# A change to a kernel

A Trainium2 kernel in Tile for eight cores. Each change is traced through the code before it is run; then its result is given, and at the end why.

## The inputs

From the reference program:

~~~python
kernel_name = 'mk_seq_postln_d1_jaxref_r2_3c4de4'
_drawn_inputs = setup_float32
def setup_float32(seed: int=0):
    np.random.seed(seed)
    _w = jnp.asarray
    def _L0_attn_setup():
        import jax, jax.numpy as jnp
        import numpy as np
        B, S, D_IN, D_H = (8, 1024, 512, 512)
        LR = 0.01
        key = jax.random.key(0)
        ks = jax.random.split(key, 6)
        return {'in_seq': jax.random.normal(ks[0], (B, S, D_IN), jnp.float32), 'theta_K': jax.random.normal(ks[1], (D_H, D_IN), jnp.float32) * 0.02, 'theta_V': jax.random.normal(ks[2], (D_H, D_IN), jnp.float32) * 0.02, 'theta_Q': jax.random.normal(ks[3], (D_H, D_IN), jnp.float32) * 0.02, 'W0': jax.random.normal(ks[4], (D_H, D_H), jnp.float32) * 0.02, 'b0': jnp.zeros((D_H,), jnp.float32)}
    _L0_attn_in = _L0_attn_setup()
    def _L0_ffn_setup():
        import jax, jax.numpy as jnp
        import numpy as np
        E = 8
        K = 2
        key = jax.random.key(0)
        ks = jax.random.split(key, 8)
        B, T, d = (4, 1024, 512)
        h = 4 * d // E
        s = 0.02
        X = jax.random.normal(ks[0], (B, T, d), jnp.float32)
        routing_W = jax.random.normal(ks[1], (E, d), jnp.float32) * s
        expert_bias = jnp.zeros((E,), jnp.float32)
        sW1 = jax.random.normal(ks[2], (d, h), jnp.float32) * s
        sb1 = jnp.zeros((h,), jnp.float32)
        sW2 = jax.random.normal(ks[3], (h, d), jnp.float32) * s
        sb2 = jnp.zeros((d,), jnp.float32)
        rW1 = jax.random.normal(ks[4], (E, d, h), jnp.float32) * s
        rb1 = jnp.zeros((E, h), jnp.float32)
        rW2 = jax.random.normal(ks[5], (E, h, d), jnp.float32) * s
        rb2 = jnp.zeros((E, d), jnp.float32)
        return dict(X=X, routing_W=routing_W, expert_bias=expert_bias, sW1=sW1, sb1=sb1, sW2=sW2, sb2=sb2, rW1=rW1, rb1=rb1, rW2=rW2, rb2=rb2)
    _L0_ffn_in = _L0_ffn_setup()
    _d = {'L0_attn_in_seq': _L0_attn_in['in_seq'], 'L0_attn_theta_K': _L0_attn_in['theta_K'], 'L0_attn_theta_V': _L0_attn_in['theta_V'], 'L0_attn_theta_Q': _L0_attn_in['theta_Q'], 'L0_attn_W0': _L0_attn_in['W0'], 'L0_attn_b0': _L0_attn_in['b0'], 'L0_ffn_routing_W': _L0_ffn_in['routing_W'], 'L0_ffn_expert_bias': _L0_ffn_in['expert_bias'], 'L0_ffn_sW1': _L0_ffn_in['sW1'], 'L0_ffn_sb1': _L0_ffn_in['sb1'], 'L0_ffn_sW2': _L0_ffn_in['sW2'], 'L0_ffn_sb2': _L0_ffn_in['sb2'], 'L0_ffn_rW1': _L0_ffn_in['rW1'], 'L0_ffn_rb1': _L0_ffn_in['rb1'], 'L0_ffn_rW2': _L0_ffn_in['rW2'], 'L0_ffn_rb2': _L0_ffn_in['rb2']}
    _x0 = _d['L0_attn_in_seq']
    _d['L0_attn_in_seq'] = jax.random.normal(jax.random.fold_in(jax.random.key(0), 1), (2, 4096, 512), dtype=_x0.dtype)
    del _x0
    return _d
def setup_float32(seed=0):
    import zlib
    import numpy as np
    out = dict(_drawn_inputs(seed))
    spreads = {'L0_attn_b0': (0.0, 0.1),
     'L0_ffn_expert_bias': (0.0, 0.1),
     'L0_ffn_sb1': (0.0, 0.506),
     'L0_ffn_sb2': (0.0, 0.1),
     'L0_ffn_rb1': (0.0, 0.324),
     'L0_ffn_rb2': (0.0, 0.1)}
    factors = {'L0_attn_theta_K': 3.154, 'L0_attn_theta_V': 3.217}
    for name, (base, spread) in spreads.items():
        noise = np.random.default_rng([zlib.crc32(name.encode()), seed]).standard_normal(out[name].shape)
        drawn = base * np.exp(spread * noise) if base else spread * noise
        out[name] = jnp.asarray(drawn.astype(out[name].dtype))
    for name, factor in factors.items():
        out[name] = (out[name] * factor).astype(out[name].dtype)
    return out
def setup_inputs():
    return {k: jnp.asarray(v).astype(jnp.bfloat16) for k, v in setup_float32(0).items()}
~~~

## The kernel

This version passes the check below.

~~~python
import concourse.bass as bass
import concourse.tile as tile
from concourse import mybir
from concourse.libnrt import PhysicalAddress, get_dma_mask_from_physical, logical_to_physical_core_id
BF = mybir.dt.bfloat16
F32 = mybir.dt.float32
U32 = mybir.dt.uint32
ALU = mybir.AluOpType
ACT = mybir.ActivationFunctionType
P = 128
NB = 8
T = NB * P
D = 512
KC = 4
H = 256
E = 8
BETA = 0.01 * 2.0 / D
EPS = 1e-5
GROUPS = [list(range(8))]
SF = KC * 513 + 8
AF = 2 * KC * P + P
def input_shard_spec():
    seg = ("core_b", "hbm")
    return {
        "L0_attn_in_seq": ("core_a", seg, None),
        "L0_attn_theta_V": (seg, None),
        "L0_attn_W0": (seg, None),
        "L0_attn_b0": (seg,),
    }
NARM = 512
def _target(arm, rank):
    lg = arm.logical - arm.logical % 8 + rank
    ph = logical_to_physical_core_id(lg, arm.node_id_4, trn_type="TRN2")
    return ph, PhysicalAddress.from_phys(ph, node_id=arm.node_id_4)
def _engines(arm, ph):
    return [e for e in range(16) if get_dma_mask_from_physical(arm.pa.phys, ph) >> e & 1]
def _mask(engines):
    return sum(1 << e for e in engines)
def kernel(tc, ins, outs):
    nc = tc.nc
    out = outs[0]
    mm = nc.tensor.matmul
    x_in = ins["L0_attn_in_seq"]
    NPIECE = 4
    BP = NB // NPIECE
    res_out = [nc.dram_tensor("res_all%d" % q, [7, BP, P, D], BF) for q in range(NPIECE)]
    flip = [0]
    def evac(dst, src, scale=None, bias=None):
        flip[0] ^= 1
        if flip[0]:
            if scale is None:
                nc.scalar.copy(dst, src)
            else:
                nc.scalar.activation(dst, src, ACT.Copy, scale=scale, bias=bias or 0.0)
        else:
            if scale is None:
                nc.vector.tensor_copy(dst, src)
            elif bias is None:
                nc.vector.tensor_scalar(dst, src, scale, None, op0=ALU.mult)
            else:
                nc.vector.tensor_scalar(dst, src, scale, bias, op0=ALU.mult, op1=ALU.add)
    import contextlib
    es = contextlib.ExitStack()
    with es:
        const = es.enter_context(tc.tile_pool(name="const", bufs=1))
        ps = es.enter_context(tc.tile_pool(name="ps", bufs=8, space=bass.MemoryType.PSUM))
        def pst(shape=(P, 512), dt=F32):
            return ps.tile(list(shape), dt, name="acc", tag="acc")
        xh = const.tile([P, NB, D + 1], BF, name="xh")
        x2 = const.tile([P, NB, D], BF, name="x2")
        x2T = const.tile([P, KC, T], BF, name="x2T")
        W1 = const.tile([P, 9, KC, H], BF, name="W1")
        W2 = const.tile([P, 9, 2, D], BF, name="W2")
        b1 = const.tile([P, 18], F32, name="b1")
        b2 = const.tile([16, D], BF, name="b2")
        rWT = const.tile([P, KC, E], BF, name="rWT")
        eb = const.tile([1, E], BF, name="eb")
        ident = const.tile([P, P], BF, name="ident")
        ones = const.tile([P, P], BF, name="ones")
        sAll = const.tile([P, 4, SF], BF, name="sAll")
        rcv = const.tile([P, 4, AF], BF, name="rcv")
        cc = es.enter_context(tc.collective(
            replica_groups=GROUPS, sems=2 + NPIECE,
            shared_outs=[sAll[:], rcv[:]] + [r[:, :, :, :] for r in res_out]))
        def to_group(dst_of, src_of, sem):
            for arm in tc.SwitchCoreId([mybir.EngineType.Pool], n=NARM):
                rank = arm.logical % 8
                tr = []
                for c in range(4):
                    ph, pa = _target(arm, rank - rank % 4 + c)
                    en = _engines(arm, ph)[c::4]
                    tr.append(bass.RemoteDMATransfer(
                        dma_engine_mask=_mask(en), srcs=[src_of(c)],
                        dsts=[bass.Dst(dst_of(rank % 4), rid=pa.rid, pnc=pa.pnc, write_sem=sem.sem)]))
                cc.remote_dma_fused(tr)
        wk = es.enter_context(tc.tile_pool(name="wk", bufs=2))
        at = tc.tile_pool(name="attn", bufs=1)
        ap_ = at.__enter__()
        thK = ap_.tile([P, KC, D], BF, name="thK")
        thQ = ap_.tile([P, KC, D], BF, name="thQ")
        thV = ap_.tile([P, D], BF, name="thV")
        W0 = ap_.tile([P, D], BF, name="W0")
        b0 = ap_.tile([1, P], BF, name="b0")
        nhalf = const.tile([P, 1], F32, name="nhalf")
        phalf = const.tile([P, 1, 1], F32, name="phalf")
        nc.gpsimd.memset(nhalf[:], -0.5)
        nc.gpsimd.memset(phalf[:], 0.5)
        xv = x_in[0].rearrange("(n p) d -> p n d", p=P)
        for i in range(NB):
            eng = nc.sync if i % 2 == 0 else nc.scalar
            eng.dma_start(out=xh[:, i, 0:D], in_=xv[:, i, :])
            if i == 1:
                nc.sync.dma_start(out=thK[:], in_=ins["L0_attn_theta_K"][:, :].rearrange("(c p) d -> p c d", p=P))
        nc.scalar.dma_start(out=thQ[:], in_=ins["L0_attn_theta_Q"][:, :].rearrange("(c p) d -> p c d", p=P))
        nc.sync.dma_start(out=thV[:], in_=ins["L0_attn_theta_V"][:, :])
        nc.sync.dma_start(out=W0[:], in_=ins["L0_attn_W0"][:, :])
        nc.sync.dma_start(out=b0[:], in_=ins["L0_attn_b0"][None, :])
        nc.gpsimd.memset(ones[:], 1.0)
        nc.gpsimd.memset(xh[:, :, D:D + 1], 1.0)
        nc.gpsimd.affine_select(out=ident[:], in_=ones[:], pattern=[[-1, P]], compare_op=ALU.is_equal,
                                fill=0.0, base=0, channel_multiplier=1)
        maskS = ap_.tile([P, P], F32, name="maskS")
        maskP = ap_.tile([P, P], F32, name="maskP")
        nc.gpsimd.memset(maskS[:], -BETA)
        nc.gpsimd.memset(maskP[:], BETA)
        nc.gpsimd.affine_select(out=maskS[:], in_=maskS[:], pattern=[[1, P]], compare_op=ALU.is_gt,
                                fill=0.0, base=0, channel_multiplier=-1)
        nc.gpsimd.affine_select(out=maskP[:], in_=maskP[:], pattern=[[1, P]], compare_op=ALU.is_ge,
                                fill=0.0, base=0, channel_multiplier=-1)
        def transpose_to(dst, srcs):
            t = pst((P, len(srcs), P), BF)
            for k, s in enumerate(srcs):
                nc.tensor.transpose(t[:, k, :], s, ident[:])
            evac(dst, t[:])
        xT = ap_.tile([P, KC, T], BF, name="xT")
        thKT = ap_.tile([P, KC, D], BF, name="thKT", tag="thT")
        for i in range(NB):
            transpose_to(xT[:, :, i * P:(i + 1) * P], [xh[:, i, k * P:(k + 1) * P] for k in range(KC)])
            if i == 1:
                for c in range(KC):
                    transpose_to(thKT[:, :, c * P:(c + 1) * P], [thK[:, c, k * P:(k + 1) * P] for k in range(KC)])
        KT = ap_.tile([P, KC, T], BF, name="KT")
        Kh = ap_.tile([P, NB, D + 1], BF, name="Kh", tag="Kh")
        nc.gpsimd.memset(Kh[:, :, D:D + 1], 1.0)
        for n in range(2):
            for m in range(KC):
                a = pst()
                for k in range(KC):
                    mm(a[:], lhsT=thKT[:, k, m * P:(m + 1) * P], rhs=xT[:, k, n * 512:(n + 1) * 512],
                       start=(k == 0), stop=(k == KC - 1))
                evac(KT[:, m, n * 512:(n + 1) * 512], a[:])
        AT = ap_.tile([P, 36 * P], BF, name="AT", tag="AT")
        def tri(t, j, t0, w):
            o = (NB * j - j * (j - 1) // 2) * P + t0 - j * P
            return t[:, o:o + w]
        def tri_scores(dst, lT, rT, scale, mask):
            for j in range(NB):
                t0 = j * P
                a = pst((P, P))
                for k in range(KC):
                    mm(a[:], lhsT=lT[:, k, t0:t0 + P], rhs=rT[:, k, t0:t0 + P], start=(k == 0), stop=(k == KC - 1))
                nc.vector.scalar_tensor_tensor(out=tri(dst, j, t0, P), in0=a[:], scalar=1.0, in1=mask[:],
                                               op0=ALU.add, op1=ALU.mult)
            for j in range(NB):
                t0 = (j + 1) * P
                while t0 < T:
                    w = min(512, T - t0)
                    a = pst((P, w))
                    for k in range(KC):
                        mm(a[:], lhsT=lT[:, k, j * P:(j + 1) * P], rhs=rT[:, k, t0:t0 + w],
                           start=(k == 0), stop=(k == KC - 1))
                    evac(tri(dst, j, t0, w), a[:], scale, scale)
                    t0 += w
        tri_scores(AT, KT, KT, -BETA, maskS)
        inv_p = tc.tile_pool(name="inv", bufs=2)
        inv = inv_p.__enter__()
        TT = None
        NT = inv.tile([P, NB, P], BF, name="NT", tag="NT")
        Nn = inv.tile([P, NB, P], BF, name="Nn", tag="Nn")
        TT = inv.tile([P, NB, P], BF, name="TT", tag="TT")
        for j in range(NB):
            nc.gpsimd.tensor_copy(NT[:, j, :], tri(AT, j, j * P, P))
            nc.vector.tensor_tensor(TT[:, j, :], tri(AT, j, j * P, P), ident[:], op=ALU.add)
        for h in range(2):
            transpose_to(Nn[:, 4 * h:4 * h + 4, :], [tri(AT, j, j * P, P) for j in range(4 * h, 4 * h + 4)])
        for lev in range(6):
            NT2 = inv.tile([P, NB, P], BF, name="NT2", tag="NT")
            Nn2 = inv.tile([P, NB, P], BF, name="Nn2", tag="Nn")
            TT2 = inv.tile([P, NB, P], BF, name="TT2", tag="TT")
            for h in range(2):
                js = range(4 * h, 4 * h + 4)
                a = pst((P, 4, P))
                for q, j in enumerate(js):
                    mm(a[:, q, :], lhsT=NT[:, j, :], rhs=Nn[:, j, :], start=True, stop=True)
                evac(Nn2[:, 4 * h:4 * h + 4, :], a[:])
                if lev < 5:
                    a = pst((P, 4, P))
                    for q, j in enumerate(js):
                        mm(a[:, q, :], lhsT=Nn[:, j, :], rhs=NT[:, j, :], start=True, stop=True)
                    evac(NT2[:, 4 * h:4 * h + 4, :], a[:])
            for h in range(2):
                js = range(4 * h, 4 * h + 4)
                a = pst((P, 4, P))
                for q, j in enumerate(js):
                    mm(a[:, q, :], lhsT=Nn2[:, j, :], rhs=TT[:, j, :], start=True, stop=True)
                nc.vector.tensor_tensor(TT2[:, 4 * h:4 * h + 4, :], a[:], TT[:, 4 * h:4 * h + 4, :], op=ALU.add)
            NT, Nn, TT = NT2, Nn2, TT2
        Zx = ap_.tile([P, NB, D + 1], BF, name="Zx")
        halves = [(0, 256), (256, 513)]
        for i in range(NB):
            for (c0, c1) in halves:
                if i == 0:
                    rhs = xh[:, 0, c0:c1]
                else:
                    a = pst((P, c1 - c0))
                    for j in range(i):
                        mm(a[:], lhsT=tri(AT, j, i * P, P), rhs=Zx[:, j, c0:c1], start=(j == 0), stop=(j == i - 1))
                    r = inv.tile([P, 257], BF, name="r", tag="r", bufs=4)
                    nc.vector.tensor_tensor(r[:, 0:c1 - c0], a[:], xh[:, i, c0:c1], op=ALU.add)
                    rhs = r[:, 0:c1 - c0]
                a2 = pst((P, c1 - c0))
                mm(a2[:], lhsT=TT[:, i, :], rhs=rhs, start=True, stop=True)
                nc.scalar.copy(Zx[:, i, c0:c1], a2[:])
        for i in range(NB):
            transpose_to(Kh[:, i, 0:D].rearrange("p (c q) -> p c q", c=KC),
                         [KT[:, k, i * P:(i + 1) * P] for k in range(KC)])
        sS = ap_.tile([P, SF], BF, name="sS")
        nc.gpsimd.memset(sS[:, KC * 513:], 0.0)
        for c in range(KC):
            for (c0, c1) in halves:
                a = pst((P, c1 - c0))
                for i in range(NB):
                    mm(a[:], lhsT=Zx[:, i, c * P:(c + 1) * P], rhs=Kh[:, i, c0:c1], start=(i == 0), stop=(i == NB - 1))
                evac(sS[:, c * 513 + c0:c * 513 + c1], a[:], BETA)
        a = pst((P, 8))
        for c in range(KC):
            for i in range(NB):
                mm(a[:, c:c + 1], lhsT=Kh[:, i, c * P:(c + 1) * P], rhs=Zx[:, i, D:D + 1], start=(i == 0), stop=(i == NB - 1))
        for i in range(NB):
            mm(a[:, 4:5], lhsT=ones[:], rhs=Zx[:, i, D:D + 1], start=(i == 0), stop=(i == NB - 1))
        nc.vector.tensor_scalar(sS[:, KC * 513:KC * 513 + 5], a[:, 0:5], BETA, None, op0=ALU.mult)
        to_group(lambda r: sAll[:, r, :], lambda c: sS[:], cc.sems[0])
        cc.wait_inc(cc.sems[0], 16, acquire=[sAll[:]])
        w0T = ap_.tile([P, KC, P], BF, name="w0T")
        thVT = ap_.tile([P, KC, P], BF, name="thVT")
        transpose_to(w0T[:], [W0[:, k * P:(k + 1) * P] for k in range(KC)])
        transpose_to(thVT[:], [thV[:, k * P:(k + 1) * P] for k in range(KC)])
        Est = ap_.tile([P, KC, P], F32, name="Est")
        Wst = ap_.tile([P, KC, P], F32, name="Wst")
        bst = ap_.tile([P, P], F32, name="bst")
        a = pst((P, KC, P))
        for c in range(KC):
            for k in range(KC):
                mm(a[:, c, :], lhsT=thK[:, k, c * P:(c + 1) * P], rhs=w0T[:, k, :], start=(k == 0), stop=(k == KC - 1))
        nc.vector.tensor_tensor(Est[:], thVT[:], a[:], op=ALU.subtract)
        nc.vector.tensor_copy(Wst[:], w0T[:])
        a = pst((P, P))
        mm(a[:], lhsT=ones[0:1, :], rhs=b0[:], start=True, stop=True)
        nc.vector.tensor_copy(bst[:], a[:])
        thQT = ap_.tile([P, KC, D], BF, name="thQT", tag="thT")
        for c in range(KC):
            transpose_to(thQT[:, :, c * P:(c + 1) * P], [thQ[:, c, k * P:(k + 1) * P] for k in range(KC)])
        QT = ap_.tile([P, KC, T], BF, name="QT")
        for n in range(2):
            for m in range(KC):
                a = pst()
                for k in range(KC):
                    mm(a[:], lhsT=thQT[:, k, m * P:(m + 1) * P], rhs=xT[:, k, n * 512:(n + 1) * 512],
                       start=(k == 0), stop=(k == KC - 1))
                evac(QT[:, m, n * 512:(n + 1) * 512], a[:])
        PT = ap_.tile([P, 36 * P], BF, name="PT")
        tri_scores(PT, KT, QT, BETA, maskP)
        sMy = sAll
        snd = ap_.tile([P, 4, AF], BF, name="snd", tag="Kh")
        for j in range(4):
            Wb = snd[:, j, 0:512].rearrange("p (c q) -> p c q", c=KC)
            Eb = snd[:, j, 512:1024].rearrange("p (c q) -> p c q", c=KC)
            nc.vector.tensor_copy(Eb, Est[:])
            nc.scalar.copy(Wb, Wst[:])
            nc.vector.tensor_copy(snd[:, j, 1024:1152], bst[:])
            if j < 3:
                a = pst((P, KC, P))
                for c in range(KC):
                    for k in range(KC):
                        mm(a[:, c, :], lhsT=sMy[:, j, k * 513 + c * P:k * 513 + (c + 1) * P], rhs=Eb[:, k, :],
                           start=(k == 0), stop=(k == KC - 1))
                ab = pst((P, P))
                for k in range(KC):
                    mm(ab[:], lhsT=sMy[:, j, k * 513 + 512:k * 513 + 513].to_broadcast([P, P]), rhs=Eb[:, k, :],
                       start=(k == 0), stop=(k == KC - 1))
                s1f = inv.tile([P, 8], F32, name="s1f", tag="s1f")
                nc.vector.tensor_scalar(s1f[:, 0:5], sMy[:, j, KC * 513:KC * 513 + 5], -1.0, None, op0=ALU.mult)
                Bm = inv.tile([P, KC, P], F32, name="Bm", tag="Bm")
                Bb = inv.tile([P, KC, P], BF, name="Bb", tag="Bb")
                for c in range(KC):
                    nc.vector.scalar_tensor_tensor(out=Bm[:, c, :], in0=bst[:], scalar=s1f[:, c:c + 1], in1=a[:, c, :],
                                                   op0=ALU.mult, op1=ALU.add)
                nc.scalar.copy(Bb[:], Bm[:])
                a = pst((P, KC, P))
                for c in range(KC):
                    for k in range(KC):
                        mm(a[:, c, :], lhsT=thK[:, k, c * P:(c + 1) * P], rhs=Bb[:, k, :], start=(k == 0), stop=(k == KC - 1))
                nc.vector.tensor_tensor(Est[:], Est[:], a[:], op=ALU.subtract)
                nc.gpsimd.tensor_tensor(Wst[:], Wst[:], Bm[:], op=ALU.add)
                nc.vector.scalar_tensor_tensor(out=ab[:], in0=bst[:], scalar=s1f[:, 4:5], in1=ab[:], op0=ALU.mult, op1=ALU.add)
                nc.vector.tensor_tensor(bst[:], bst[:], ab[:], op=ALU.add)
        to_group(lambda r: rcv[:, r, :], lambda c: snd[:, c, :], cc.sems[1])
        cc.wait_inc(cc.sems[1], 16, acquire=[rcv[:]])
        st = rcv
        PZT = ap_.tile([P, KC, T], BF, name="PZT", tag="AT")
        wrow = ap_.tile([1, T], BF, name="wrow")
        for n in range(2):
            smax = 4 * (n + 1)
            for m in range(KC + 1):
                lo, hi = (m * P, (m + 1) * P) if m < KC else (D, D + 1)
                a = pst((hi - lo, 512))
                for s in range(smax):
                    o = max(0, s * P - n * 512)
                    mm(a[:, o:512], lhsT=Zx[:, s, lo:hi], rhs=tri(PT, s, n * 512 + o, 512 - o),
                       start=(s == 0), stop=(s == smax - 1))
                if m < KC:
                    evac(PZT[:, m, n * 512:(n + 1) * 512], a[:])
                else:
                    nc.scalar.activation(wrow[:, n * 512:(n + 1) * 512], a[:], ACT.Copy, scale=-1.0, bias=1.0)
        def layernorm(dst, y):
            stt = wk.tile([P, 6], F32, name="stt", tag="stt", bufs=4)
            mv = wk.tile([P, 4], F32, name="mv", tag="mv", bufs=4)
            nc.vector.bn_stats(stt[:], y)
            nc.vector.bn_aggr(mv[:, 0:2], stt[:])
            nc.vector.tensor_scalar(mv[:, 1:2], mv[:, 1:2], EPS, None, op0=ALU.add)
            nc.gpsimd.tensor_tensor(mv[:, 2:3], mv[:, 1:2], nhalf[:, 0:1], op=ALU.pow)
            nc.vector.scalar_tensor_tensor(out=mv[:, 3:4], in0=mv[:, 0:1], scalar=-1.0, in1=mv[:, 2:3],
                                           op0=ALU.mult, op1=ALU.mult)
            nc.scalar.activation(dst, y, ACT.Identity, bias=mv[:, 3:4], scale=mv[:, 2:3])
        for i in range(NB):
            a = pst()
            tb = slice(i * P, (i + 1) * P)
            for k in range(KC):
                mm(a[:], lhsT=QT[:, k, tb], rhs=st[:, :, k * P:(k + 1) * P], start=(k == 0), stop=False)
            for k in range(KC):
                mm(a[:], lhsT=PZT[:, k, tb], rhs=st[:, :, 512 + k * P:512 + (k + 1) * P], start=False, stop=False)
            mm(a[:], lhsT=wrow[:, tb], rhs=st[0:1, :, 1024:1152], start=False, stop=True)
            y = wk.tile([P, D], F32, name="y", tag="y", bufs=3)
            nc.vector.tensor_tensor(y[:], a[:], xh[:, i, 0:D], op=ALU.add)
            layernorm(x2[:, i, :], y[:])
            transpose_to(x2T[:, :, tb], [x2[:, i, k * P:(k + 1) * P] for k in range(KC)])
        inv_p.__exit__(None, None, None)
        at.__exit__(None, None, None)
        nc.sync.dma_start(out=W1[:, 0:8], in_=ins["L0_ffn_rW1"][:, :, :].rearrange("e (c p) h -> p e c h", p=P))
        nc.sync.dma_start(out=W1[:, 8], in_=ins["L0_ffn_sW1"][:, :].rearrange("(c p) h -> p c h", p=P))
        nc.scalar.dma_start(out=W2[:, 0:8], in_=ins["L0_ffn_rW2"][:, :, :].rearrange("e (c p) d -> p e c d", p=P))
        nc.scalar.dma_start(out=W2[:, 8], in_=ins["L0_ffn_sW2"][:, :].rearrange("(c p) d -> p c d", p=P))
        nc.sync.dma_start(out=b2[0:8, :], in_=ins["L0_ffn_rb2"][:, :])
        nc.sync.dma_start(out=b2[8:9, :], in_=ins["L0_ffn_sb2"][None, :])
        nc.sync.dma_start(out=eb[:], in_=ins["L0_ffn_expert_bias"][None, :])
        b1r = wk.tile([18, P], BF, name="b1r", bufs=1)
        nc.sync.dma_start(out=b1r[0:16, :], in_=ins["L0_ffn_rb1"][:, :].rearrange("e (c p) -> (e c) p", p=P))
        nc.sync.dma_start(out=b1r[16:18, :], in_=ins["L0_ffn_sb1"][:].rearrange("(c p) -> c p", p=P))
        rWr = wk.tile([E, D], BF, name="rWr", bufs=1)
        nc.sync.dma_start(out=rWr[:], in_=ins["L0_ffn_routing_W"][:, :])
        t = pst((P, 18), BF)
        nc.tensor.transpose(t[:], b1r[:], ident[0:18, 0:18])
        nc.vector.tensor_copy(b1[:], t[:])
        t = pst((P, KC, E), BF)
        for k in range(KC):
            nc.tensor.transpose(t[:, k, :], rWr[:, k * P:(k + 1) * P], ident[0:E, 0:E])
        nc.vector.tensor_copy(rWT[:], t[:])
        fp = es.enter_context(tc.tile_pool(name="ffn", bufs=1))
        L = fp.tile([P, NB, E], F32, name="L")
        gate = fp.tile([P, NB, E], F32, name="gate")
        mask = fp.tile([P, NB, E], F32, name="mask")
        cmb = fp.tile([P, NB, 16], BF, name="cmb")
        cT = fp.tile([16, T], BF, name="cT")
        cbc = fp.tile([P, E, T], BF, name="cbc")
        iota8 = fp.tile([P, E], F32, name="iota8")
        nc.gpsimd.iota(iota8[:], pattern=[[1, E]], base=0, channel_multiplier=0, allow_small_or_imprecise_dtypes=True)
        nc.gpsimd.memset(cmb[:], 0.0)
        nc.gpsimd.memset(cmb[:, :, 8:9], 1.0)
        a = pst((P, NB, E))
        for i in range(NB):
            tb = slice(i * P, (i + 1) * P)
            for k in range(KC):
                mm(a[:, i, :], lhsT=x2T[:, k, tb], rhs=rWT[:, k, :], start=(k == 0), stop=False)
            mm(a[:, i, :], lhsT=ones[0:1, :], rhs=eb[:], start=False, stop=True)
        nc.vector.tensor_copy(L[:], a[:])
        nc.scalar.activation(gate[:], L[:], ACT.Softplus)
        nc.gpsimd.tensor_tensor(gate[:], gate[:], phalf[:].to_broadcast([P, NB, E]), op=ALU.pow)
        for i in range(NB):
            m8 = wk.tile([P, 8], F32, name="m8", tag="m8")
            i8 = wk.tile([P, 8], U32, name="i8", tag="i8")
            f8 = wk.tile([P, 8], F32, name="f8", tag="f8")
            nc.vector.max(m8[:], L[:, i, :])
            nc.vector.max_index(i8[:], m8[:], L[:, i, :])
            nc.vector.tensor_copy(f8[:], i8[:])
            nc.vector.tensor_scalar(mask[:, i, :], iota8[:], f8[:, 0:1], None, op0=ALU.is_equal)
            nc.vector.scalar_tensor_tensor(out=mask[:, i, :], in0=iota8[:], scalar=f8[:, 1:2], in1=mask[:, i, :],
                                           op0=ALU.is_equal, op1=ALU.add)
        nc.vector.tensor_tensor(cmb[:, :, 0:8], gate[:], mask[:], op=ALU.mult)
        for h in range(2):
            t = pst((16, 4, P), BF)
            for q in range(4):
                nc.tensor.transpose(t[:, q, :], cmb[:, 4 * h + q, :], ident[:])
            nc.vector.tensor_copy(cT[:, h * 512:(h + 1) * 512], t[:].rearrange("p a b -> p (a b)"))
        cdr = nc.dram_tensor("cdr", [E, T], BF)
        nc.sync.dma_start(out=cdr[:, :], in_=cT[0:E, :])
        nc.sync.dma_start(out=cbc[:], in_=cdr[:, :].partition_broadcast(P))
        res = fp.tile([P, NB, D], BF, name="res")
        ov = out[:, :, :].rearrange("b s d -> (b s) d").rearrange("(r n p) d -> r n p d", r=8, p=P)
        def send(q):
            sem = cc.sems[2 + q]
            src = res[:, q * BP:(q + 1) * BP, :]
            nc.sync.dma_start(out=ov[0, q * BP:(q + 1) * BP].rearrange("n p d -> p n d"), in_=src)
            for arm in tc.SwitchCoreId([mybir.EngineType.Pool, mybir.EngineType.SP], n=NARM):
                rank = arm.logical % 8
                if rank == 0:
                    cc.wait_inc(sem, 3 * 16 + 4 * 8, acquire=[res_out[q][:, :, :, :]])
                    nc.sync.dma_start(out=ov[1:8, q * BP:(q + 1) * BP], in_=res_out[q][:, :, :, :])
                else:
                    ph, pa = _target(arm, 0)
                    cc.remote_dma(res_out[q][rank - 1].rearrange("n p d -> p n d"), src, remote_sem=sem,
                                  pid=pa.pnc, routing_id=pa.rid, dma_engine_mask=_mask(_engines(arm, ph)))
        hs = None
        for n in range(2):
            hs = fp.tile([P, 18, 512], BF, name="hs", tag="hs", bufs=2)
            for e in [8] + list(range(8)):
                for m in range(2):
                    a = pst()
                    for k in range(KC):
                        mm(a[:], lhsT=W1[:, e, k, m * P:(m + 1) * P], rhs=x2T[:, k, n * 512:(n + 1) * 512],
                           start=(k == 0), stop=(k == KC - 1))
                    q = 2 * e + m
                    if e == 8:
                        nc.scalar.activation(hs[:, q, :], a[:], ACT.Silu, bias=b1[:, q:q + 1])
                    else:
                        hh = wk.tile([P, 512], BF, name="hh", tag="hh", bufs=3)
                        nc.scalar.activation(hh[:], a[:], ACT.Silu, bias=b1[:, q:q + 1])
                        nc.vector.tensor_tensor(hs[:, q, :], hh[:], cbc[:, e, n * 512:(n + 1) * 512], op=ALU.mult)
            for i in range(4 * n, 4 * n + 4):
                a = pst()
                o = (i - 4 * n) * P
                for q in [16, 17] + list(range(16)):
                    mm(a[:], lhsT=hs[:, q, o:o + P], rhs=W2[:, q // 2, q % 2, :], start=(q == 16), stop=False)
                mm(a[:], lhsT=cT[0:9, i * P:(i + 1) * P], rhs=b2[0:9, :], start=False, stop=True)
                y = wk.tile([P, D], F32, name="y", tag="y", bufs=3)
                nc.vector.tensor_tensor(y[:], a[:], x2[:, i, :], op=ALU.add)
                layernorm(res[:, i, :], y[:])
                if i % BP == BP - 1:
                    send(i // BP)
~~~

## The check

Each version is built for the chip and then run in the instruction-level simulator with its race detector on. The run must end, and the outputs must be finite and agree with the reference within bounds. A version can fail by a data race, a semaphore race, a deadlock, NaN or inf, wrong values, a read of memory that it has not written, or a refusal by the build. The simulator fills memory that was never written with NaN and refuses most reads of bytes that still belong to an earlier tile. Tile gives a tile its slot at its first write; tiles of one tag take their slots in the order in which the code first writes them, while other ready work may be reordered; a deadlock over slots is found when the kernel is built.

## Change 1, to the kernel above

~~~diff
--- before.py
+++ after.py
@@ -85,14 +85,10 @@
         def to_group(dst_of, src_of, sem):
             for arm in tc.SwitchCoreId([mybir.EngineType.Pool], n=NARM):
                 rank = arm.logical % 8
-                tr = []
                 for c in range(4):
                     ph, pa = _target(arm, rank - rank % 4 + c)
-                    en = _engines(arm, ph)[c::4]
-                    tr.append(bass.RemoteDMATransfer(
-                        dma_engine_mask=_mask(en), srcs=[src_of(c)],
-                        dsts=[bass.Dst(dst_of(rank % 4), rid=pa.rid, pnc=pa.pnc, write_sem=sem.sem)]))
-                cc.remote_dma_fused(tr)
+                    cc.remote_dma(dst_of(rank % 4), src_of(c), remote_sem=sem, pid=pa.pnc, routing_id=pa.rid,
+                                  dma_engine_mask=_mask(_engines(arm, ph)))
         wk = es.enter_context(tc.tile_pool(name="wk", bufs=2))
         at = tc.tile_pool(name="attn", bufs=1)
         ap_ = at.__enter__()
@@ -102,19 +98,25 @@
         W0 = ap_.tile([P, D], BF, name="W0")
         b0 = ap_.tile([1, P], BF, name="b0")
         nhalf = const.tile([P, 1], F32, name="nhalf")
-        phalf = const.tile([P, 1, 1], F32, name="phalf")
         nc.gpsimd.memset(nhalf[:], -0.5)
-        nc.gpsimd.memset(phalf[:], 0.5)
         xv = x_in[0].rearrange("(n p) d -> p n d", p=P)
-        for i in range(NB):
-            eng = nc.sync if i % 2 == 0 else nc.scalar
+        def ld_x(eng, i):
             eng.dma_start(out=xh[:, i, 0:D], in_=xv[:, i, :])
-            if i == 1:
-                nc.sync.dma_start(out=thK[:], in_=ins["L0_attn_theta_K"][:, :].rearrange("(c p) d -> p c d", p=P))
-        nc.scalar.dma_start(out=thQ[:], in_=ins["L0_attn_theta_Q"][:, :].rearrange("(c p) d -> p c d", p=P))
-        nc.sync.dma_start(out=thV[:], in_=ins["L0_attn_theta_V"][:, :])
-        nc.sync.dma_start(out=W0[:], in_=ins["L0_attn_W0"][:, :])
-        nc.sync.dma_start(out=b0[:], in_=ins["L0_attn_b0"][None, :])
+        ld_x(nc.sync, 0)
+        nc.scalar.dma_start(out=thK[:], in_=ins["L0_attn_theta_K"][:, :].rearrange("(c p) d -> p c d", p=P))
+        for i in range(1, NB):
+            ld_x(nc.sync, i)
+        nc.scalar.dma_start(out=W0[:], in_=ins["L0_attn_W0"][:, :])
+        nc.scalar.dma_start(out=thV[:], in_=ins["L0_attn_theta_V"][:, :])
+        nc.scalar.dma_start(out=b0[:], in_=ins["L0_attn_b0"][None, :])
+        nc.sync.dma_start(out=thQ[:], in_=ins["L0_attn_theta_Q"][:, :].rearrange("(c p) d -> p c d", p=P))
+        nc.sync.dma_start(out=W1[:, 0:8], in_=ins["L0_ffn_rW1"][:, :, :].rearrange("e (c p) h -> p e c h", p=P))
+        nc.sync.dma_start(out=W1[:, 8], in_=ins["L0_ffn_sW1"][:, :].rearrange("(c p) h -> p c h", p=P))
+        nc.sync.dma_start(out=W2[:, 0:8], in_=ins["L0_ffn_rW2"][:, :, :].rearrange("e (c p) d -> p e c d", p=P))
+        nc.sync.dma_start(out=W2[:, 8], in_=ins["L0_ffn_sW2"][:, :].rearrange("(c p) d -> p c d", p=P))
+        nc.sync.dma_start(out=b2[0:8, :], in_=ins["L0_ffn_rb2"][:, :])
+        nc.sync.dma_start(out=b2[8:9, :], in_=ins["L0_ffn_sb2"][None, :])
+        nc.sync.dma_start(out=eb[:], in_=ins["L0_ffn_expert_bias"][None, :])
         nc.gpsimd.memset(ones[:], 1.0)
         nc.gpsimd.memset(xh[:, :, D:D + 1], 1.0)
         nc.gpsimd.affine_select(out=ident[:], in_=ones[:], pattern=[[-1, P]], compare_op=ALU.is_equal,
@@ -149,6 +151,22 @@
                     mm(a[:], lhsT=thKT[:, k, m * P:(m + 1) * P], rhs=xT[:, k, n * 512:(n + 1) * 512],
                        start=(k == 0), stop=(k == KC - 1))
                 evac(KT[:, m, n * 512:(n + 1) * 512], a[:])
+        w0T = ap_.tile([P, KC, P], BF, name="w0T")
+        thVT = ap_.tile([P, KC, P], BF, name="thVT")
+        transpose_to(w0T[:], [W0[:, k * P:(k + 1) * P] for k in range(KC)])
+        transpose_to(thVT[:], [thV[:, k * P:(k + 1) * P] for k in range(KC)])
+        Est = ap_.tile([P, KC, P], F32, name="Est")
+        Wst = ap_.tile([P, KC, P], F32, name="Wst")
+        bst = ap_.tile([P, P], F32, name="bst")
+        a = pst((P, KC, P))
+        for c in range(KC):
+            for k in range(KC):
+                mm(a[:, c, :], lhsT=thK[:, k, c * P:(c + 1) * P], rhs=w0T[:, k, :], start=(k == 0), stop=(k == KC - 1))
+        nc.vector.tensor_tensor(Est[:], thVT[:], a[:], op=ALU.subtract)
+        nc.vector.tensor_copy(Wst[:], w0T[:])
+        a = pst((P, P))
+        mm(a[:], lhsT=ones[0:1, :], rhs=b0[:], start=True, stop=True)
+        nc.vector.tensor_copy(bst[:], a[:])
         AT = ap_.tile([P, 36 * P], BF, name="AT", tag="AT")
         def tri(t, j, t0, w):
             o = (NB * j - j * (j - 1) // 2) * P + t0 - j * P
@@ -240,36 +258,7 @@
             mm(a[:, 4:5], lhsT=ones[:], rhs=Zx[:, i, D:D + 1], start=(i == 0), stop=(i == NB - 1))
         nc.vector.tensor_scalar(sS[:, KC * 513:KC * 513 + 5], a[:, 0:5], BETA, None, op0=ALU.mult)
         to_group(lambda r: sAll[:, r, :], lambda c: sS[:], cc.sems[0])
-        cc.wait_inc(cc.sems[0], 16, acquire=[sAll[:]])
-        w0T = ap_.tile([P, KC, P], BF, name="w0T")
-        thVT = ap_.tile([P, KC, P], BF, name="thVT")
-        transpose_to(w0T[:], [W0[:, k * P:(k + 1) * P] for k in range(KC)])
-        transpose_to(thVT[:], [thV[:, k * P:(k + 1) * P] for k in range(KC)])
-        Est = ap_.tile([P, KC, P], F32, name="Est")
-        Wst = ap_.tile([P, KC, P], F32, name="Wst")
-        bst = ap_.tile([P, P], F32, name="bst")
-        a = pst((P, KC, P))
-        for c in range(KC):
-            for k in range(KC):
-                mm(a[:, c, :], lhsT=thK[:, k, c * P:(c + 1) * P], rhs=w0T[:, k, :], start=(k == 0), stop=(k == KC - 1))
-        nc.vector.tensor_tensor(Est[:], thVT[:], a[:], op=ALU.subtract)
-        nc.vector.tensor_copy(Wst[:], w0T[:])
-        a = pst((P, P))
-        mm(a[:], lhsT=ones[0:1, :], rhs=b0[:], start=True, stop=True)
-        nc.vector.tensor_copy(bst[:], a[:])
-        thQT = ap_.tile([P, KC, D], BF, name="thQT", tag="thT")
-        for c in range(KC):
-            transpose_to(thQT[:, :, c * P:(c + 1) * P], [thQ[:, c, k * P:(k + 1) * P] for k in range(KC)])
-        QT = ap_.tile([P, KC, T], BF, name="QT")
-        for n in range(2):
-            for m in range(KC):
-                a = pst()
-                for k in range(KC):
-                    mm(a[:], lhsT=thQT[:, k, m * P:(m + 1) * P], rhs=xT[:, k, n * 512:(n + 1) * 512],
-                       start=(k == 0), stop=(k == KC - 1))
-                evac(QT[:, m, n * 512:(n + 1) * 512], a[:])
-        PT = ap_.tile([P, 36 * P], BF, name="PT")
-        tri_scores(PT, KT, QT, BETA, maskP)
+        cc.wait_inc(cc.sems[0], 64, acquire=[sAll[:]], expected_ns=7000)
         sMy = sAll
         snd = ap_.tile([P, 4, AF], BF, name="snd", tag="Kh")
         for j in range(4):
@@ -305,8 +294,21 @@
                 nc.vector.scalar_tensor_tensor(out=ab[:], in0=bst[:], scalar=s1f[:, 4:5], in1=ab[:], op0=ALU.mult, op1=ALU.add)
                 nc.vector.tensor_tensor(bst[:], bst[:], ab[:], op=ALU.add)
         to_group(lambda r: rcv[:, r, :], lambda c: snd[:, c, :], cc.sems[1])
-        cc.wait_inc(cc.sems[1], 16, acquire=[rcv[:]])
+        cc.wait_inc(cc.sems[1], 64, acquire=[rcv[:]], expected_ns=4500)
         st = rcv
+        thQT = ap_.tile([P, KC, D], BF, name="thQT", tag="thT")
+        for c in range(KC):
+            transpose_to(thQT[:, :, c * P:(c + 1) * P], [thQ[:, c, k * P:(k + 1) * P] for k in range(KC)])
+        QT = ap_.tile([P, KC, T], BF, name="QT")
+        for n in range(2):
+            for m in range(KC):
+                a = pst()
+                for k in range(KC):
+                    mm(a[:], lhsT=thQT[:, k, m * P:(m + 1) * P], rhs=xT[:, k, n * 512:(n + 1) * 512],
+                       start=(k == 0), stop=(k == KC - 1))
+                evac(QT[:, m, n * 512:(n + 1) * 512], a[:])
+        PT = ap_.tile([P, 36 * P], BF, name="PT")
+        tri_scores(PT, KT, QT, BETA, maskP)
         PZT = ap_.tile([P, KC, T], BF, name="PZT", tag="AT")
         wrow = ap_.tile([1, T], BF, name="wrow")
         for n in range(2):
@@ -332,7 +334,10 @@
             nc.vector.scalar_tensor_tensor(out=mv[:, 3:4], in0=mv[:, 0:1], scalar=-1.0, in1=mv[:, 2:3],
                                            op0=ALU.mult, op1=ALU.mult)
             nc.scalar.activation(dst, y, ACT.Identity, bias=mv[:, 3:4], scale=mv[:, 2:3])
-        for i in range(NB):
+        man = es.enter_context(contextlib.ExitStack())
+        man.enter_context(tc.manual_schedule(engines={mybir.EngineType.PE}))
+        L = wk.tile([P, NB, E], F32, name="L", bufs=1)
+        def attn_out(i):
             a = pst()
             tb = slice(i * P, (i + 1) * P)
             for k in range(KC):
@@ -343,16 +348,12 @@
             y = wk.tile([P, D], F32, name="y", tag="y", bufs=3)
             nc.vector.tensor_tensor(y[:], a[:], xh[:, i, 0:D], op=ALU.add)
             layernorm(x2[:, i, :], y[:])
-            transpose_to(x2T[:, :, tb], [x2[:, i, k * P:(k + 1) * P] for k in range(KC)])
-        inv_p.__exit__(None, None, None)
-        at.__exit__(None, None, None)
-        nc.sync.dma_start(out=W1[:, 0:8], in_=ins["L0_ffn_rW1"][:, :, :].rearrange("e (c p) h -> p e c h", p=P))
-        nc.sync.dma_start(out=W1[:, 8], in_=ins["L0_ffn_sW1"][:, :].rearrange("(c p) h -> p c h", p=P))
-        nc.scalar.dma_start(out=W2[:, 0:8], in_=ins["L0_ffn_rW2"][:, :, :].rearrange("e (c p) d -> p e c d", p=P))
-        nc.scalar.dma_start(out=W2[:, 8], in_=ins["L0_ffn_sW2"][:, :].rearrange("(c p) d -> p c d", p=P))
-        nc.sync.dma_start(out=b2[0:8, :], in_=ins["L0_ffn_rb2"][:, :])
-        nc.sync.dma_start(out=b2[8:9, :], in_=ins["L0_ffn_sb2"][None, :])
-        nc.sync.dma_start(out=eb[:], in_=ins["L0_ffn_expert_bias"][None, :])
+        def attn_T(i):
+            transpose_to(x2T[:, :, i * P:(i + 1) * P], [x2[:, i, k * P:(k + 1) * P] for k in range(KC)])
+        for i in range(NB):
+            attn_out(i)
+            if i >= 2:
+                attn_T(i - 2)
         b1r = wk.tile([18, P], BF, name="b1r", bufs=1)
         nc.sync.dma_start(out=b1r[0:16, :], in_=ins["L0_ffn_rb1"][:, :].rearrange("e (c p) -> (e c) p", p=P))
         nc.sync.dma_start(out=b1r[16:18, :], in_=ins["L0_ffn_sb1"][:].rearrange("(c p) -> c p", p=P))
@@ -365,46 +366,60 @@
         for k in range(KC):
             nc.tensor.transpose(t[:, k, :], rWr[:, k * P:(k + 1) * P], ident[0:E, 0:E])
         nc.vector.tensor_copy(rWT[:], t[:])
+        inv_p.__exit__(None, None, None)
+        at.__exit__(None, None, None)
         fp = es.enter_context(tc.tile_pool(name="ffn", bufs=1))
-        L = fp.tile([P, NB, E], F32, name="L")
         gate = fp.tile([P, NB, E], F32, name="gate")
         mask = fp.tile([P, NB, E], F32, name="mask")
         cmb = fp.tile([P, NB, 16], BF, name="cmb")
         cT = fp.tile([16, T], BF, name="cT")
         cbc = fp.tile([P, E, T], BF, name="cbc")
+        res = fp.tile([P, NB, D], BF, name="res")
         iota8 = fp.tile([P, E], F32, name="iota8")
         nc.gpsimd.iota(iota8[:], pattern=[[1, E]], base=0, channel_multiplier=0, allow_small_or_imprecise_dtypes=True)
         nc.gpsimd.memset(cmb[:], 0.0)
         nc.gpsimd.memset(cmb[:, :, 8:9], 1.0)
-        a = pst((P, NB, E))
-        for i in range(NB):
-            tb = slice(i * P, (i + 1) * P)
-            for k in range(KC):
-                mm(a[:, i, :], lhsT=x2T[:, k, tb], rhs=rWT[:, k, :], start=(k == 0), stop=False)
-            mm(a[:, i, :], lhsT=ones[0:1, :], rhs=eb[:], start=False, stop=True)
-        nc.vector.tensor_copy(L[:], a[:])
-        nc.scalar.activation(gate[:], L[:], ACT.Softplus)
-        nc.gpsimd.tensor_tensor(gate[:], gate[:], phalf[:].to_broadcast([P, NB, E]), op=ALU.pow)
-        for i in range(NB):
-            m8 = wk.tile([P, 8], F32, name="m8", tag="m8")
-            i8 = wk.tile([P, 8], U32, name="i8", tag="i8")
-            f8 = wk.tile([P, 8], F32, name="f8", tag="f8")
-            nc.vector.max(m8[:], L[:, i, :])
-            nc.vector.max_index(i8[:], m8[:], L[:, i, :])
-            nc.vector.tensor_copy(f8[:], i8[:])
-            nc.vector.tensor_scalar(mask[:, i, :], iota8[:], f8[:, 0:1], None, op0=ALU.is_equal)
-            nc.vector.scalar_tensor_tensor(out=mask[:, i, :], in0=iota8[:], scalar=f8[:, 1:2], in1=mask[:, i, :],
-                                           op0=ALU.is_equal, op1=ALU.add)
-        nc.vector.tensor_tensor(cmb[:, :, 0:8], gate[:], mask[:], op=ALU.mult)
-        for h in range(2):
-            t = pst((16, 4, P), BF)
-            for q in range(4):
-                nc.tensor.transpose(t[:, q, :], cmb[:, 4 * h + q, :], ident[:])
-            nc.vector.tensor_copy(cT[:, h * 512:(h + 1) * 512], t[:].rearrange("p a b -> p (a b)"))
-        cdr = nc.dram_tensor("cdr", [E, T], BF)
-        nc.sync.dma_start(out=cdr[:, :], in_=cT[0:E, :])
-        nc.sync.dma_start(out=cbc[:], in_=cdr[:, :].partition_broadcast(P))
-        res = fp.tile([P, NB, D], BF, name="res")
+        hs = [fp.tile([P, 18, 512], BF, name="hs%d" % n) for n in range(2)]
+        def ffn1(n, e):
+            for m in range(2):
+                a = pst()
+                for k in range(KC):
+                    mm(a[:], lhsT=W1[:, e, k, m * P:(m + 1) * P], rhs=x2T[:, k, n * 512:(n + 1) * 512],
+                       start=(k == 0), stop=(k == KC - 1))
+                q = 2 * e + m
+                nc.scalar.activation(hs[n][:, q, :], a[:], ACT.Silu, bias=b1[:, q:q + 1])
+                if e < 8:
+                    nc.vector.tensor_tensor(hs[n][:, q, :], hs[n][:, q, :], cbc[:, e, n * 512:(n + 1) * 512], op=ALU.mult)
+        def routing(blocks):
+            i0, i1 = blocks[0], blocks[-1] + 1
+            a = pst((P, len(blocks), E))
+            for i in blocks:
+                tb = slice(i * P, (i + 1) * P)
+                for k in range(KC):
+                    mm(a[:, i - i0, :], lhsT=x2T[:, k, tb], rhs=rWT[:, k, :], start=(k == 0), stop=False)
+                mm(a[:, i - i0, :], lhsT=ones[0:1, :], rhs=eb[:], start=False, stop=True)
+            nc.vector.tensor_copy(L[:, i0:i1, :], a[:])
+            for i in blocks:
+                m8 = wk.tile([P, 8], F32, name="m8", tag="m8")
+                i8 = wk.tile([P, 8], U32, name="i8", tag="i8")
+                f8 = wk.tile([P, 8], F32, name="f8", tag="f8")
+                nc.vector.max(m8[:], L[:, i, :])
+                nc.vector.max_index(i8[:], m8[:], L[:, i, :])
+                nc.vector.tensor_copy(f8[:], i8[:])
+                nc.vector.tensor_scalar(mask[:, i, :], iota8[:], f8[:, 0:1], None, op0=ALU.is_equal)
+                nc.vector.scalar_tensor_tensor(out=mask[:, i, :], in0=iota8[:], scalar=f8[:, 1:2], in1=mask[:, i, :],
+                                               op0=ALU.is_equal, op1=ALU.add)
+        def combine_T():
+            for h in range(2):
+                t = pst((16, 4, P), BF)
+                for q in range(4):
+                    nc.tensor.transpose(t[:, q, :], cmb[:, 4 * h + q, :], ident[:])
+                nc.vector.tensor_copy(cT[:, h * 512:(h + 1) * 512], t[:].rearrange("p a b -> p (a b)"))
+            cdr = nc.dram_tensor("cdr", [E, T], BF)
+            for h in range(2):
+                nc.sync.dma_start(out=cdr[:, h * 512:(h + 1) * 512], in_=cT[0:E, h * 512:(h + 1) * 512])
+                nc.sync.dma_start(out=cbc[:, :, h * 512:(h + 1) * 512],
+                                  in_=cdr[:, h * 512:(h + 1) * 512].partition_broadcast(P))
         ov = out[:, :, :].rearrange("b s d -> (b s) d").rearrange("(r n p) d -> r n p d", r=8, p=P)
         def send(q):
             sem = cc.sems[2 + q]
@@ -419,30 +434,38 @@
                     ph, pa = _target(arm, 0)
                     cc.remote_dma(res_out[q][rank - 1].rearrange("n p d -> p n d"), src, remote_sem=sem,
                                   pid=pa.pnc, routing_id=pa.rid, dma_engine_mask=_mask(_engines(arm, ph)))
-        hs = None
-        for n in range(2):
-            hs = fp.tile([P, 18, 512], BF, name="hs", tag="hs", bufs=2)
-            for e in [8] + list(range(8)):
-                for m in range(2):
-                    a = pst()
-                    for k in range(KC):
-                        mm(a[:], lhsT=W1[:, e, k, m * P:(m + 1) * P], rhs=x2T[:, k, n * 512:(n + 1) * 512],
-                           start=(k == 0), stop=(k == KC - 1))
-                    q = 2 * e + m
-                    if e == 8:
-                        nc.scalar.activation(hs[:, q, :], a[:], ACT.Silu, bias=b1[:, q:q + 1])
-                    else:
-                        hh = wk.tile([P, 512], BF, name="hh", tag="hh", bufs=3)
-                        nc.scalar.activation(hh[:], a[:], ACT.Silu, bias=b1[:, q:q + 1])
-                        nc.vector.tensor_tensor(hs[:, q, :], hh[:], cbc[:, e, n * 512:(n + 1) * 512], op=ALU.mult)
-            for i in range(4 * n, 4 * n + 4):
-                a = pst()
-                o = (i - 4 * n) * P
-                for q in [16, 17] + list(range(16)):
-                    mm(a[:], lhsT=hs[:, q, o:o + P], rhs=W2[:, q // 2, q % 2, :], start=(q == 16), stop=False)
-                mm(a[:], lhsT=cT[0:9, i * P:(i + 1) * P], rhs=b2[0:9, :], start=False, stop=True)
-                y = wk.tile([P, D], F32, name="y", tag="y", bufs=3)
-                nc.vector.tensor_tensor(y[:], a[:], x2[:, i, :], op=ALU.add)
-                layernorm(res[:, i, :], y[:])
-                if i % BP == BP - 1:
-                    send(i // BP)
+        def ffn2(i):
+            n = i // 4
+            a = pst()
+            o = (i - 4 * n) * P
+            for q in [16, 17] + list(range(16)):
+                mm(a[:], lhsT=hs[n][:, q, o:o + P], rhs=W2[:, q // 2, q % 2, :], start=(q == 16), stop=False)
+            mm(a[:], lhsT=cT[0:9, i * P:(i + 1) * P], rhs=b2[0:9, :], start=False, stop=True)
+            y = wk.tile([P, D], F32, name="y", tag="y", bufs=3)
+            nc.vector.tensor_tensor(y[:], a[:], x2[:, i, :], op=ALU.add)
+            layernorm(res[:, i, :], y[:])
+        routing([0, 1, 2, 3])
+        attn_T(6)
+        ffn1(0, 8)
+        attn_T(7)
+        routing([4, 5, 6, 7])
+        nc.scalar.activation(gate[:], L[:], ACT.Softplus)
+        nc.scalar.activation(gate[:], gate[:], ACT.Sqrt)
+        nc.vector.tensor_tensor(cmb[:, :, 0:8], gate[:], mask[:], op=ALU.mult)
+        ffn1(0, 0)
+        ffn1(0, 1)
+        combine_T()
+        for e in range(2, 8):
+            ffn1(0, e)
+        ffn1(1, 8)
+        for i in range(4):
+            ffn2(i)
+            if i % BP == BP - 1:
+                send(i // BP)
+        for e in range(8):
+            ffn1(1, e)
+        for i in range(4, 8):
+            ffn2(i)
+            if i % BP == BP - 1:
+                send(i // BP)
+        man.close()
~~~

### Trace

1. The diff, hunk by hunk.
- `to_group`: one fused transfer with split engine sets becomes four `cc.remote_dma` calls on one semaphore, each with every engine of `_engines`.
- Loads: `phalf` goes; x goes on SP, `thK`, `W0`, `thV`, `b0` on ACT; `W1`, `W2`, `b2`, `eb` move to the start.
- `w0T`, `thVT`, `Est`, `Wst`, `bst` move before `AT`.
- Waits become 64; `thQT`, `QT`, `PT` move after the second wait.
- `manual_schedule` on PE opens; `L` goes to `wk`; `attn_out` and `attn_T` split, with a lag of two.
- Pools `inv` and `attn` close after `rWT` is made; `res` moves up.
- `hs` becomes two tiles; `ffn1`, `routing`, `combine_T`, `ffn2` become functions; `hh` goes; the square root moves from Pool `pow` to ACT `Sqrt`.
- A hand-written call order closes the kernel.

2. Semaphore counts. Does 64 match what arrives? Before, destination c received from each of four senders a transfer on `_engines(...)[c::4]`, and the wait was 16, so each share was 4 engines and the full set inside a group of four holds 16. Now each sender uses `_mask(_engines(arm, ph))`, all 16. Four senders, own core included, give 4 × 16 = 64. Both `cc.sems[0]` and `cc.sems[1]` carry exactly one round, so no smaller set of increments can meet 64. The waits sit ahead of the first reads, `sMy[:, j, ...]` and `st[:, :, ...]`, with `acquire` naming the buffers. This closes.

3. Early loads. `W1`, `W2`, `b2` and `eb` are `const` tiles with one slot each and no earlier owner. Their first readers are `ffn1`, `ffn2` and `routing`, later in the code. `b2[0:9]` is read, and rows 0:8 and 8:9 are written. All closed by the moved `dma_start` lines.

4. The moved E/W block. `w0T` reads `W0`, `ident`; the affine_select that writes `ident` stands before. `mm` for `Est` reads `thK`, loaded at the start. `b0` and `ones` are written too. `Est` is first altered in the j loop, later. Nothing in the tri or inverse code writes these names. This closes.

5. Moved `thQT`, `QT`, `PT`. `thQT` shares tag `thT`, one slot, with `thKT`, whose last reader is the KT loop; release comes well before. `snd` takes the slot of `Kh`, last read in the `sS` and column sums before the send. `PZT` takes the slot of `AT`, whose last reads are in the Zx loop. `PT` is written by `tri_scores(PT, KT, QT, BETA, maskP)` before the PZT loop reads it. No cycle over slots appears.

6. Attention output under the fixed PE order. i = 0 and 1 run `attn_out` only; i = 2 runs `attn_out(2)`, then `attn_T(0)`; i = 7 ends with `attn_T(5)`. `attn_T(6)` and `attn_T(7)` come later. Do matmuls read `x2T` too early? `routing([0, 1, 2, 3])` needs blocks 0 to 3, all transposed. `ffn1(0, 8)` reads columns 0:512, again blocks 0 to 3. `routing([4, 5, 6, 7])` follows `attn_T(7)`. Closed. Each PSUM tile has its evacuation on ACT or DVE that needs nothing later on PE, so eight slots do not lock here.

7. Pools and space. `inv` and `attn` now close after the last `attn_out`, and later calls use only `x2`, `x2T`, `W1`, `W2` and `ffn` or `wk` tiles. `wk` loses `hh` (3 × 1024 bytes per partition) and gains `L` (256). `ffn` keeps two `hs` of 18432 bytes. Growth is nil.

8. Gate. `gate` = Softplus(`L`), then `ACT.Sqrt` in place, then `cmb` on DVE with `mask`. All of `L` and `mask` is written by both routing calls first; blocks 0..3 and 4..7 cover eight. ACT SBUF operands are legal. `nhalf` still has its memset, and `phalf` has no reader left.

9. Who writes `cbc` before its first read? The only writer is in `combine_T`:
`nc.sync.dma_start(out=cbc[:, :, h * 512:(h + 1) * 512], ...)`.
The reader is in `ffn1`:
`nc.vector.tensor_tensor(hs[n][:, q, :], hs[n][:, q, :], cbc[:, e, n * 512:(n + 1) * 512], op=ALU.mult)`, guarded by `if e < 8`.
The call order at the end is `routing([4, 5, 6, 7])`, gate, `ffn1(0, 0)`, `ffn1(0, 1)`, `combine_T()`, then e = 2..7.

Trip n = 0, e = 8: the guard skips the multiply. Trip n = 0, e = 0, m = 0: q = 0, ACT writes `hs[0][:, 0, :]`, then DVE reads `cbc[:, 0, 0:512]`. At that point in the code no instruction has written any byte of `cbc`. The same holds for m = 1 and for e = 1, four reads in all. e = 2 is the first read after the writer.

10. Could the scheduler cure this by reordering? Dependencies follow the order in which accesses are traced. A read traced before a write makes the later DMA wait for the read, not the reverse. `manual_schedule` names only PE, and nothing printed lets DVE's operand refer to a later write. `cT` and `cdr`, which feed `cbc`, are also written inside `combine_T`, so no earlier copy exists under another name.

What lies there? `cbc` is a fresh tile of the `ffn` pool, opened after `at.__exit__`, so its region is either space that belonged to attention tiles or bytes that were never written. Its slot is given at a first write, which has not occurred at the read. Either way the operand has no valid content.

11. The rest, briefly. `ffn2` reads `cT[0:9, ...]` after `combine_T`. `hs[1]` columns for e = 8 are written before, and e = 0..7 before `ffn2(4)`. `send` fires at i = 1, 3, 5, 7, matching four pieces, each after `layernorm` of its two blocks; the count 3 × 16 + 4 × 8 is untouched. These close.

12. Weighing. One fault stands: the four multiplies of `ffn1(0, 0)` and `ffn1(0, 1)` precede every write of `cbc`, on every schedule. The forecast is a read of memory not yet written, or of bytes left from an earlier tile, met before any output could be compared. A NaN or wrong values would only be consequences. Whether the builder objects to the operand first is not shown by the printed lines.

Verdict before the run: it reads memory that it has not written, or goes out of bounds (chance of passing: 4 in 100).

### Result

The version read memory that it had not written, or went out of bounds.

~~~text
concourse.bass_interp.WorkerFailure: Worker process crashed during simulation: 3 (exit code 1), 4 (exit code 1), 5 (exit code 1), 6 (exit code 1), 7 (exit code 1), 8 (exit code 1)
Worker 3 raised RuntimeError: Attempt to read data for sbuf tensor cbc_5762 (id: 119) accessed memory that's potentially conflicting with
- thK_122 (line 95, id: 19)
(The other workers' errors are in this exception's `raised`, and on stderr.)
~~~

## Trying a fix

Step 9 found this: worker 3's message names `cbc_5762` as read while its bytes still belong to `thK_122` of line 95. The `attn` pool left them, and the multiplies of `ffn1(0, 0)` and `ffn1(0, 1)` come before `combine_T()`, which must come first.

~~~diff
--- before.py
+++ after.py
@@ -453,10 +453,8 @@
         nc.scalar.activation(gate[:], gate[:], ACT.Sqrt)
         nc.vector.tensor_tensor(cmb[:, :, 0:8], gate[:], mask[:], op=ALU.mult)
-        ffn1(0, 0)
-        ffn1(0, 1)
+        ffn1(1, 8)
         combine_T()
-        for e in range(2, 8):
+        for e in range(8):
             ffn1(0, e)
-        ffn1(1, 8)
         for i in range(4):
             ffn2(i)
~~~

Every multiply now follows both DMAs into `cbc`. `ffn1(1, 8)` skips the multiply, has all of `x2T` after `attn_T(7)`, and gives PE work before the transposes of `cmb`. No tile or count is added. The fixed PE order waits for the gate chain, which needs nothing later on PE. The remaining risk is a second fault behind the early crash, in the sends or the pool reuse, since no later step has been run. Chance of passing: 85 in 100.

The patched version passed the check.

The pass confirms that the order around `cbc` was the fault and that the feared second fault, in the sends or the pool reuse, does not show in this check; the patched version was not run on a chip. The patch cures the fault. It gives up part of the change's overlap: 8 matmuls of `ffn1(1, 8)` stand before `combine_T()` in place of the 16 of the two calls.

## Why change 1 failed

The rule that decides it is that a read traced before the only writer of its operand gets nothing from that writer. It comes from how Tile orders accesses, as the code traces them. Before change 1, both `cdr` DMAs were issued ahead of the whole `hs` loop.

A chip would be harmed (not run): by the code, the four products would use leftover bytes as combine weights for the first 512 tokens.

The trace in hindsight. The forecast was right, by the true cause. Step 9 decided it, and step 10 ruled out a cure by reordering. Recounted, four reads, 64 = 4 × 16, 18432 bytes per `hs` and 256 for `L` hold. One sentence of step 7 is false: the later calls do not use only `x2`, `x2T`, `W1`, `W2` and `ffn` or `wk` tiles, for they also read `rWT`, `ones`, `eb`, `b1`, `b2`, `ident` and, in `layernorm`, `nhalf`. All seven are `const` tiles, and the PSUM tiles come from `ps`, which stays open, so closing `inv` and `attn` takes nothing from them and that step's conclusion holds.

The result settles two doubts: step 10's choice between unwritten and leftover bytes (the read meets bytes left by `thK`), and step 12's doubt whether the builder objects first (the version reached simulation). Step 2's sixteen engines rest on `get_dma_mask_from_physical`, whose body is not printed; the patched version passes with the waits of 64 unchanged.

To carry over. When a loop body becomes a function whose calls are interleaved by hand with the call that fills one of its operands, list the final call order and check that each read of it, here of `cbc` for e < 8, comes after the write that it needs.
